# A change to a kernel

A Trainium2 kernel in Tile for eight cores. Each change is traced through the code before it is run; then its result is given, and at the end why.

## The inputs

From the reference program:

~~~python
kernel_name = 'mk_decoder_preln_d1_seqx_r4_874529'
~~~

The reference program's inputs, by name, type and shape, before any split over the cores:

~~~text
x: bfloat16 [2, 1024, 256]
ctx_1024: bfloat16 [2, 77, 256]
L0_attn_g1: bfloat16 [256]
L0_attn_Wq: bfloat16 [1024, 256]
L0_attn_Wkv: bfloat16 [128, 256]
L0_attn_Wout: bfloat16 [256, 1024]
L0_attn_g2: bfloat16 [256]
L0_xattn_W_q: bfloat16 [256, 256]
L0_xattn_b_q: bfloat16 [256]
L0_xattn_W_k: bfloat16 [256, 256]
L0_xattn_b_k: bfloat16 [256]
L0_xattn_W_v: bfloat16 [256, 256]
L0_xattn_b_v: bfloat16 [256]
L0_xattn_W_out: bfloat16 [256, 256]
L0_xattn_b_out: bfloat16 [256]
L0_ffn_w_router: bfloat16 [256, 4]
L0_ffn_w_v: bfloat16 [4, 256, 2048]
L0_ffn_w_proj: bfloat16 [4, 1024, 256]
~~~

## The kernel

This version passes the check below. Lines that stand in the diff are not repeated here, as marked.

~~~python
import math
import concourse.bass as bass
import concourse.tile as tile
from concourse import masks, mybir
A = mybir.AluOpType
AF = mybir.ActivationFunctionType
BF = mybir.dt.bfloat16
F32 = mybir.dt.float32
X = mybir.AxisListType.X
EPS = 1e-5
def bc(ap, axis, n):
    sh = list(ap.shape)
    sh[axis] = n
    return ap.broadcast_to(sh)
def input_shard_spec():
    return {"x": ("core_a", None, None), "ctx_1024": ("core_a", None, None)}
def kernel(tc, ins, outs):
    nc = tc.nc
    out = outs[0]
    pid = nc.partition_id()
    j = nc.snap(pid % 4) if hasattr(nc, "snap") else pid % 4
# ... lines 22 to 220 stand in the diff
                    n_ = 128 - lo
                    sp = big()
                    for par in range(2):
                        T.matmul(sp[:, par * 512:par * 512 + 4 * n_].rearrange("p (m q) -> p m q", m=4),
# ... lines 225 to 270 stand in the diff
                             start=(o == 0 and t == 0), stop=True, skip_group_check=True)
            k2 = c.tile([128, 2, 77], BF, name="k2")
            for o in range(2):
# ... lines 274 to 281 stand in the diff
                    pu = big()
                    for hh in range(2):
                        T.matmul(pu[:, hh * 512:hh * 512 + 308], lhsT=wx["q"][:, o, t * 128:(t + 1) * 128],
# ... lines 285 to 336 stand in the diff
                    for tt in range(2):
# ... lines 338 to 347 stand in the diff
            o2 = w.tile([128, 16, 16], BF, name="o2")
# ... lines 349 to 407 stand in the diff
            cc.remote_dma_broadcast_einops(every[:], y[:].rearrange("p a b -> p (a b)"), remote_sem=recv,
                                           repeat="R p f -> S p R f")
            cc.wait_inc(recv, 16, acquire=[every[:]])
        ov = out[:].rearrange("b (t p j) d -> p b j t d", t=2, p=128, j=4)
        for b in range(2):
            for jj in range(4):
                nc.sync.dma_start(out=ov[:, b, jj], in_=every[:, b * 4 + jj, :].rearrange("p (t d) -> p t d", t=2))
~~~

## The check

Each version is built for the chip and then run in the instruction-level simulator with its race detector on. The run must end, and the outputs must be finite and agree with the reference within bounds. A version can fail by a data race, a semaphore race, a deadlock, NaN or inf, wrong values, a read of memory that it has not written, or a refusal by the build. The simulator fills memory that was never written with NaN and refuses most reads of bytes that still belong to an earlier tile. Tile gives a tile its slot at its first write; tiles of one tag take their slots in the order in which the code first writes them, while other ready work may be reordered; a deadlock over slots is found when the kernel is built. The race detector takes semaphore waits and drains, with what follows from them, as order. Queue order serves between TensorE's matmuls and transposes, except in the row-tile case below; on another engine it does not order a compute instruction's write after an earlier compute instruction's read, whatever the distance. It also counts as data races, when nothing orders them, two engines on one PSUM bank and 32-partition quadrant, reads included; two matmuls from different row tiles of one tiling mode into one bank and quadrant; and two Pool instructions in which different Q7 cores both read or both write the same 16 partitions, the cores being counted from each operand's start partition. A wait on an engine's compute instruction covers its earlier compute instructions. Most reads of SBUF or PSUM bytes last written under another tensor's name are refused, padding included.

## Change 1, to the kernel above

~~~diff
--- before.py
+++ after.py
@@ -22,199 +22,217 @@
     x, ctx = ins["x"], ins["ctx_1024"]
     V, S, G, T = nc.vector, nc.scalar, nc.gpsimd, nc.tensor
     with tc.sbuf_pool(name="c", bufs=1) as c, tc.sbuf_pool(name="w", bufs=2) as w, \
-            tc.psum_pool(name="ps", bufs=2) as ps:
-        def big(name="S", dt=F32):
-            return ps.tile([128, 1024 if dt == F32 else 2048], dt, name=name, tag="S")
-        def misc(dt=F32, name="misc"):
-            return ps.tile([128, 512 if dt == F32 else 1024], dt, name=name, tag="misc")
-        def acc(dt=F32, name="acc"):
-            return ps.tile([128, 512], dt, name=name, tag="acc")
+            tc.psum_pool(name="ps", bufs=4) as ps:
+        def big(dt=F32):
+            return ps.tile([128, 1024 if dt == F32 else 2048], dt, name="S", tag="S")
+        S.preload_act_table_set("natural_log_exp_and_others")
         xo = c.tile([128, 2, 256], BF, name="xo")
         xk = c.tile([128, 8, 256], BF, name="xk")
         wq = c.tile([128, 8, 256], BF, name="wq")
         wkv = c.tile([128, 256], BF, name="wkv")
         xs = x[0].rearrange("(i j) d -> j i d", j=4)
-        nc.sync.dma_start(out=xo[:], in_=xs[bass.ds(j, 1)].rearrange("j (t p) d -> p (j t) d", p=128))
-        nc.sync.dma_start(out=xk[:], in_=x[0].rearrange("(k p) d -> p k d", p=128))
-        nc.sync.dma_start(out=wkv[:], in_=ins["L0_attn_Wkv"][:, :])
-        nc.sync.dma_start(out=wq[:], in_=ins["L0_attn_Wq"][:].rearrange("(m p) d -> p m d", p=128))
+        xsj = xs[bass.ds(j, 1)].rearrange("j (t p) d -> p (j t) d", p=128)
+        xkv = x[0].rearrange("(k p) d -> p k d", p=128)
+        sy = nc.sync
+        nc.scalar.dma_start(out=wkv[:], in_=ins["L0_attn_Wkv"][:, :])
+        wqv = ins["L0_attn_Wq"][:].rearrange("(m p) d -> p m d", p=128)
+        nc.scalar.dma_start(out=wq[:], in_=wqv)
+        sy.dma_start(out=xk[:, 0:4, :], in_=xkv[:, 0:4, :])
+        sy.dma_start(out=xo[:], in_=xsj)
         g1 = c.tile([128, 2], BF, name="g1")
-        nc.sync.dma_start(out=g1[:], in_=ins["L0_attn_g1"][:].rearrange("(t p) -> p t", p=128), )
+        sy.dma_start(out=g1[:], in_=ins["L0_attn_g1"][:].rearrange("(t p) -> p t", p=128), )
+        sy.dma_start(out=xk[:, 4:8, :], in_=xkv[:, 4:8, :])
         wout = c.tile([128, 2, 1024], BF, name="wout")
-        nc.sync.dma_start(out=wout[:], in_=ins["L0_attn_Wout"][:].rearrange("(t p) d -> p t d", p=128))
+        sy.dma_start(out=wout[:], in_=ins["L0_attn_Wout"][:].rearrange("(t p) d -> p t d", p=128))
+        cx = c.tile([77, 256], BF, name="cx")
+        sy.dma_start(out=cx[:], in_=ctx[0])
+        wx = {}
+        for n in ("k", "q", "v", "out"):
+            wx[n] = c.tile([128, 2, 256], BF, name="wx" + n)
+            sy.dma_start(out=wx[n][:], in_=ins["L0_xattn_W_" + n][:].rearrange("(t p) d -> p t d", p=128))
+        bq = c.tile([128, 2], BF, name="bq")
+        sy.dma_start(out=bq[:], in_=ins["L0_xattn_b_q"][:].rearrange("(t p) -> p t", p=128))
+        bk = c.tile([128, 2], BF, name="bk")
+        sy.dma_start(out=bk[:], in_=ins["L0_xattn_b_k"][:].rearrange("(t p) -> p t", p=128))
+        bvb = c.tile([77, 256], BF, name="bvb")
+        sy.dma_start(out=bvb[:], in_=bc(ins["L0_xattn_b_v"][:].unsqueeze(0), 0, 77))
         g2b = c.tile([128, 256], BF, name="g2b")
-        nc.sync.dma_start(out=g2b[:], in_=bc(ins["L0_attn_g2"][:].unsqueeze(0), 0, 128))
-        cx = c.tile([77, 256], BF, name="cx")
-        nc.scalar.dma_start(out=cx[:], in_=ctx[0])
-        wx = {}
-        for n in ("q", "k", "v", "out"):
-            wx[n] = c.tile([128, 2, 256], BF, name="wx" + n)
-            nc.scalar.dma_start(out=wx[n][:], in_=ins["L0_xattn_W_" + n][:].rearrange("(t p) d -> p t d", p=128))
-        bq = c.tile([128, 2], BF, name="bq")
-        nc.scalar.dma_start(out=bq[:], in_=ins["L0_xattn_b_q"][:].rearrange("(t p) -> p t", p=128))
-        bk = c.tile([128, 2], BF, name="bk")
-        nc.scalar.dma_start(out=bk[:], in_=ins["L0_xattn_b_k"][:].rearrange("(t p) -> p t", p=128))
-        bvb = c.tile([77, 256], BF, name="bvb")
-        nc.scalar.dma_start(out=bvb[:], in_=bc(ins["L0_xattn_b_v"][:].unsqueeze(0), 0, 77))
+        sy.dma_start(out=g2b[:], in_=bc(ins["L0_attn_g2"][:].unsqueeze(0), 0, 128))
         bob = c.tile([128, 256], BF, name="bob")
-        nc.scalar.dma_start(out=bob[:], in_=bc(ins["L0_xattn_b_out"][:].unsqueeze(0), 0, 128))
+        sy.dma_start(out=bob[:], in_=bc(ins["L0_xattn_b_out"][:].unsqueeze(0), 0, 128))
         wr = c.tile([128, 2, 4], BF, name="wr")
-        nc.scalar.dma_start(out=wr[:], in_=ins["L0_ffn_w_router"][:].rearrange("(t p) e -> p t e", p=128))
+        sy.dma_start(out=wr[:], in_=ins["L0_ffn_w_router"][:].rearrange("(t p) e -> p t e", p=128))
         wv, wp = [], []
         for e in range(4):
             t_ = c.tile([128, 2, 2048], BF, name=f"wv{e}")
-            nc.sync.dma_start(out=t_[:], in_=ins["L0_ffn_w_v"][e].rearrange("(t p) h -> p t h", p=128))
+            sy.dma_start(out=t_[:], in_=ins["L0_ffn_w_v"][e].rearrange("(t p) h -> p t h", p=128))
             wv.append(t_)
             t_ = c.tile([128, 8, 256], BF, name=f"wp{e}")
-            nc.sync.dma_start(out=t_[:], in_=ins["L0_ffn_w_proj"][e].rearrange("(t p) h -> p t h", p=128))
+            sy.dma_start(out=t_[:], in_=ins["L0_ffn_w_proj"][e].rearrange("(t p) h -> p t h", p=128))
             wp.append(t_)
         ident = c.tile([128, 128], BF, name="ident")
         masks.make_identity(nc, ident[:])
         jt = c.tile([128, 32], F32, name="jt")
-        nc.gpsimd.iota(jt[:], pattern=[[4, 32]], base=0, channel_multiplier=-1,
-                       allow_small_or_imprecise_dtypes=True)
+        G.iota(jt[:], pattern=[[4, 32]], base=0, channel_multiplier=-1, allow_small_or_imprecise_dtypes=True)
+        epsb = c.tile([128, 1], F32, name="epsb")
+        G.memset(epsb[:], EPS)
+        eps2 = c.tile([128, 1], F32, name="eps2")
+        G.memset(eps2[:], EPS * EPS)
+        mhalf = c.tile([128, 1], F32, name="mhalf")
+        G.memset(mhalf[:], -0.5)
         sel = c.tile([128, 2], BF, name="sel")
         G.memset(sel[:], 0.0)
         G.memset(sel[0:64, 0:1], 1.0)
         G.memset(sel[64:128, 1:2], 1.0)
+        E16 = c.tile([16, 1024], BF, name="E16")
+        V.memset(E16[:], 1.0)
+        G.affine_select(out=E16[:], in_=E16[:], pattern=[[1, 1024]], compare_op=A.is_ge, fill=0.0, base=0, channel_multiplier=-64)
+        G.affine_select(out=E16[:], in_=E16[:], pattern=[[-1, 1024]], compare_op=A.is_ge, fill=0.0, base=63, channel_multiplier=64)
         bm = c.tile([128, 8], BF, name="bm")
         G.memset(bm[:], 1.0)
         G.affine_select(out=bm[:], in_=bm[:], pattern=[[-16, 8]], compare_op=A.is_ge, fill=0.0, base=0, channel_multiplier=1)
         G.affine_select(out=bm[:], in_=bm[:], pattern=[[16, 8]], compare_op=A.is_ge, fill=0.0, base=15, channel_multiplier=-1)
-        E16 = c.tile([16, 1024], BF, name="E16")
-        G.memset(E16[:], 1.0)
-        G.affine_select(out=E16[:], in_=E16[:], pattern=[[1, 1024]], compare_op=A.is_ge, fill=0.0, base=0, channel_multiplier=-64)
-        G.affine_select(out=E16[:], in_=E16[:], pattern=[[-1, 1024]], compare_op=A.is_ge, fill=0.0, base=63, channel_multiplier=64)
         iota4 = c.tile([128, 4], F32, name="iota4")
         G.iota(iota4[:], pattern=[[1, 4]], base=0, channel_multiplier=0, allow_small_or_imprecise_dtypes=True)
-        epsb = c.tile([128, 1], F32, name="epsb")
-        G.memset(epsb[:], EPS)
-        eps2 = c.tile([128, 1], F32, name="eps2")
-        G.memset(eps2[:], EPS * EPS)
-        jcol_i = c.tile([128, 1], mybir.dt.int32, name="jcol_i")
-        jcol = c.tile([128, 1], F32, name="jcol")
+        vaug = c.tile([128, 8, 65], BF, name="vaug")
+        V.memset(vaug[:], 1.0)
         mask = c.tile([128, 32], BF, name="mask")
         thr = c.tile([128, 4, 32], F32, name="thr")
         for jj in range(4):
             V.tensor_scalar(thr[:, jj, :], jt[:], float(jj), 0.0, A.add, A.is_ge)
         V.tensor_copy(mask[:], thr[:, bass.ds(j, 1), :].rearrange("p a b -> p (a b)"))
-        def stats(src_, mv, n=128):
+        ptiles = {}
+        for d in range(4):
+            ptiles[d] = [c.tile([128, 8, 128], BF, name=f"P{d}_{b}") for b in range(4 if d == 0 else 2)]
+            for t_ in ptiles[d]:
+                if d:
+                    V.memset(t_[:, :, 0:32 * d], 0.0)
+        lg = []
+        for t in range(2):
+            t_ = c.tile([128, 8], F32, name=f"lg{t}")
+            V.memset(t_[:], -3.0e38)
+            lg.append(t_)
+        def stats(src_, mv):
             st = w.tile([128, 6], F32, name="st", bufs=4)
-            V.bn_stats(st[:n], src_)
-            V.bn_aggr(mv, st[:n])
-        def rstd(dst, var, k=1.0, bias=epsb, n=128):
-            S.activation(dst, var, AF.Ln, bias=bias[:n], scale=k)
+            V.bn_stats(st[:], src_)
+            V.bn_aggr(mv, st[:])
+        def rstd_act(dst, var, k=1.0, bias=epsb):
+            S.activation(dst, var, AF.Ln, bias=bias[:], scale=k)
             S.activation(dst, dst, AF.Exp, scale=-0.5)
+        def rstd(dst, var):
+            ve = w.tile([128, 1], F32, name="ve")
+            V.tensor_scalar(ve[:], var, EPS, None, A.add)
+            G.tensor_tensor(dst, ve[:], mhalf[:], A.pow)
+        def cp(eng, d, s_):
+            if eng is S:
+                S.copy(d, s_)
+            else:
+                eng.tensor_copy(d, s_)
+        def transp(dst, blocks, eng):
+            for b0 in range(0, len(blocks), 8):
+                bl = blocks[b0:b0 + 8]
+                pt = big(BF)
+                for n_, (b, k) in enumerate(bl):
+                    T.transpose(pt[:, n_ * 128:n_ * 128 + k], b, ident[:k, :k])
+                cp(eng, dst[:, b0 * 128:(b0 + len(bl)) * 128], pt[:, :len(bl) * 128])
         mv = c.tile([128, 10, 2], F32, name="mv")
         rx = c.tile([128, 10], F32, name="rx")
+        g1f = c.tile([128, 2], F32, name="g1f")
         xnT = c.tile([128, 2, 1024], BF, name="xnT")
         xoT = c.tile([128, 2, 256], BF, name="xoT")
+        wkvT = c.tile([128, 2, 128], BF, name="wkvT")
+        wqT = c.tile([128, 2, 1024], BF, name="wqT")
+        khT = c.tile([128, 1024], BF, name="khT")
+        qh = c.tile([128, 8, 256], BF, name="qh")
+        woutT = c.tile([128, 8, 256], BF, name="woutT")
         def src(i):
             return xo[:, i, :] if i < 2 else xk[:, i - 2, :]
-        for grp in ((0, 1), (2, 3, 4, 5), (6, 7, 8, 9)):
+        def ln_group(grp):
+            lo, hi = grp[0], grp[-1] + 1
             for i in grp:
                 stats(src(i), mv[:, i, :])
-            lo, hi = grp[0], grp[-1] + 1
-            rstd(rx[:, lo:hi], mv[:, lo:hi, 1], 1.0 + EPS, eps2)
-            pt = big(dt=BF)
+            rstd_act(rx[:, lo:hi], mv[:, lo:hi, 1], 1.0 + EPS, eps2)
+            pt = big(BF)
             for n_, i in enumerate(grp):
-                xn = w.tile([128, 256], BF, name="xn", bufs=3)
+                xn = w.tile([128, 256], BF, name="xn", bufs=4)
                 V.tensor_scalar(xn[:], src(i), mv[:, i, 0:1], rx[:, i:i + 1], A.subtract, A.mult)
                 for t in range(2):
                     o = (t * len(grp) + n_) * 128
                     T.transpose(pt[:, o:o + 128], xn[:, t * 128:(t + 1) * 128], ident[:])
             for t in range(2):
                 n_ = len(grp) * 128
-                d = xoT[:, t, :] if lo == 0 else xnT[:, t, (lo - 2) * 128:(hi - 2) * 128]
-                V.tensor_scalar(d, pt[:, t * n_:(t + 1) * n_], g1[:, t:t + 1], None, A.mult)
-        def transp(dst, blocks, eng=None):
-            for b0 in range(0, len(blocks), 8):
-                bl = blocks[b0:b0 + 8]
-                pt = misc(BF)
-                for n_, (b, k) in enumerate(bl):
-                    T.transpose(pt[:, n_ * 128:n_ * 128 + k], b, ident[:k, :k])
-                nc.any.tensor_copy(dst[:, b0 * 128:(b0 + len(bl)) * 128], pt[:, :len(bl) * 128])
-        wkvT = c.tile([128, 2, 128], BF, name="wkvT")
-        transp(wkvT[:].rearrange("p a b -> p (a b)"), [(wkv[:, t * 128:(t + 1) * 128], 128) for t in range(2)])
-        wqT = c.tile([128, 2, 1024], BF, name="wqT")
-        transp(wqT[:].rearrange("p a b -> p (a b)"),
-               [(wq[:, m, t * 128:(t + 1) * 128], 128) for t in range(2) for m in range(8)])
-        khT = c.tile([128, 1024], BF, name="khT")
-        vaug = c.tile([128, 8, 65], BF, name="vaug")
-        G.memset(vaug[:], 1.0)
-        for grp in range(2):
-            pk = acc()
+                d = xoT[:, t, lo * 128:hi * 128] if lo < 2 else xnT[:, t, (lo - 2) * 128:(hi - 2) * 128]
+                S.activation(d, pt[:, t * n_:(t + 1) * n_], AF.Copy, scale=g1f[:, t:t + 1])
+        def kv_group(grp):
+            pk = big()
             for n_ in range(4):
                 kb = grp * 4 + n_
                 for t in range(2):
                     T.matmul(pk[:, n_ * 128:(n_ + 1) * 128], lhsT=xnT[:, t, kb * 128:(kb + 1) * 128], rhs=wkvT[:, t, :],
                              start=(n_ == 0 and t == 0), stop=True, skip_group_check=True)
-            pkv = pk[:].rearrange("p (n two d) -> p n two d", n=4, two=2)
+            pkv = pk[:, 0:512].rearrange("p (n two d) -> p n two d", n=4, two=2)
             sq = w.tile([128, 4, 64], F32, name="sq")
             S.activation(sq[:], pkv[:, :, 0, :], AF.Square)
             ss = w.tile([128, 4], F32, name="ss")
             V.tensor_reduce(ss[:], sq[:], X, A.add)
             V.tensor_scalar(ss[:], ss[:], 1e-24, None, A.max)
             S.activation(ss[:], ss[:], AF.Ln)
-            S.activation(ss[:], ss[:], AF.Exp, scale=-0.5)
-            V.tensor_scalar(ss[:], ss[:], 4.0, None, A.mult)
+            S.activation(ss[:], ss[:], AF.Exp, scale=-0.5, bias=ln4[:])
             kh = w.tile([128, 4, 2, 64], BF, name="kh")
             for dup in range(2):
                 V.tensor_tensor(kh[:, :, dup, :], pkv[:, :, 0, :], bc(ss[:].unsqueeze(2), 2, 64), A.mult)
-            V.tensor_copy(vaug[:, grp * 4:grp * 4 + 4, 0:64], pkv[:, :, 1, :])
-            transp(khT[:, grp * 512:(grp + 1) * 512], [(kh[:, n_].rearrange("p a b -> p (a b)"), 128) for n_ in range(4)])
-        qh = c.tile([128, 8, 256], BF, name="qh")
-        qraw = c.tile([128, 8, 256], BF, name="qraw")
-        ssq = misc()
-        for mm in range(0, 8, 4):
+            S.copy(vaug[:, grp * 4:grp * 4 + 4, 0:64], pkv[:, :, 1, :])
+            transp(khT[:, grp * 512:(grp + 1) * 512],
+                   [(kh[:, n_].rearrange("p a b -> p (a b)"), 128) for n_ in range(4)], S)
+        def q_tile(t):
             pq = big()
-            for n_ in range(4):
-                m = mm + n_
-                for t in range(2):
-                    T.matmul(pq[:, n_ * 256:(n_ + 1) * 256], lhsT=wqT[:, t, m * 128:(m + 1) * 128], rhs=xoT[:, t, :],
-                             start=(t == 0 and n_ % 2 == 0), stop=True, skip_group_check=True)
-            qr = qraw[:, mm:mm + 4, :].rearrange("p a b -> p (a b)")
-            V.tensor_copy(qr, pq[:])
-            sq2 = w.tile([128, 4, 256], BF, name="sq2")
+            for m in range(8):
+                for tt in range(2):
+                    T.matmul(pq[:, m * 128:(m + 1) * 128], lhsT=wqT[:, tt, m * 128:(m + 1) * 128],
+                             rhs=xoT[:, tt, t * 128:(t + 1) * 128],
+                             start=(tt == 0 and m % 4 == 0), stop=True, skip_group_check=True)
+            sq2 = w.tile([128, 8, 128], BF, name="sq2")
             S.activation(sq2[:].rearrange("p a b -> p (a b)"), pq[:], AF.Square)
-            for n_ in range(4):
-                for t in range(2):
-                    T.matmul(ssq[:, t * 16 + (mm + n_) * 2:t * 16 + (mm + n_) * 2 + 2], lhsT=sq2[:, n_, t * 128:(t + 1) * 128],
-                             rhs=sel[:], start=(mm == 0 and n_ == 0 and t == 0), stop=True, skip_group_check=True)
-        rq = c.tile([128, 32], F32, name="rq")
-        rqb = c.tile([128, 32], BF, name="rqb")
-        V.tensor_scalar(rq[:], ssq[:, 0:32], 1e-24 / 256.0, None, A.max)
-        S.activation(rq[:], rq[:], AF.Ln)
-        S.activation(rq[:], rq[:], AF.Exp, scale=-0.5)
-        V.tensor_scalar(rqb[:], rq[:], 4.0, None, A.mult)
-        rT = c.tile([16, 256], BF, name="rT")
-        prt = misc(BF)
-        for t in range(2):
-            T.transpose(prt[0:16, t * 128:(t + 1) * 128], rqb[:, t * 16:(t + 1) * 16], ident[:])
-        V.tensor_copy(rT[:], prt[0:16, 0:256])
-        for t in range(2):
+            qr = w.tile([128, 8, 128], BF, name="qr")
+            V.tensor_copy(qr[:].rearrange("p a b -> p (a b)"), pq[:])
+            ssq = big()
+            for m in range(8):
+                T.matmul(ssq[:, 2 * m:2 * m + 2], lhsT=sq2[:, m, :], rhs=sel[:], start=(m == 0), stop=True,
+                         skip_group_check=True)
+            rq = w.tile([128, 16], F32, name="rq")
+            V.tensor_scalar(rq[:], ssq[:, 0:16], 1e-24 / 256.0, None, A.max)
+            S.activation(rq[:], rq[:], AF.Ln)
+            rqb = w.tile([128, 16], BF, name="rqb")
+            S.activation(rqb[:], rq[:], AF.Exp, scale=-0.5, bias=ln4[:])
+            prt = big(BF)
+            T.transpose(prt[0:16, 0:128], rqb[:], ident[:])
+            rT = w.tile([16, 128], BF, name="rT")
+            V.tensor_copy(rT[:], prt[0:16, 0:128])
             pr = big()
             for m in range(8):
                 T.matmul(pr[:, m * 128:(m + 1) * 128], lhsT=E16[:, m * 128:(m + 1) * 128],
-                         rhs=rT[:, t * 128:(t + 1) * 128], start=(m % 4 == 0), stop=True, skip_group_check=True)
-            V.tensor_tensor(qh[:, :, t * 128:(t + 1) * 128], pr[:].rearrange("p (m q) -> p m q", m=8),
-                            qraw[:, :, t * 128:(t + 1) * 128], A.mult)
-        woutT = c.tile([128, 8, 256], BF, name="woutT")
-        transp_blocks = [(wout[:, t, kt * 128:(kt + 1) * 128], 128) for kt in range(8) for t in range(2)]
-        transp(woutT[:].rearrange("p a b -> p (a b)"), transp_blocks)
-        ptiles = {}
-        for d in range(4):
-            ptiles[d] = [c.tile([128, 8, 128], BF, name=f"P{d}_{b}") for b in range(3 if d == 0 else 1)]
-            for t_ in ptiles[d]:
-                if d:
-                    G.memset(t_[:], 0.0)
-        cnt = [0]
-        ao = []
+                         rhs=rT[:], start=(m % 4 == 0), stop=True, skip_group_check=True)
+            for mh in range(2):
+                V.tensor_tensor(qh[:, mh * 4:mh * 4 + 4, t * 128:(t + 1) * 128],
+                                pr[:, mh * 512:(mh + 1) * 512].rearrange("p (m q) -> p m q", m=4),
+                                qr[:, mh * 4:mh * 4 + 4, :], A.mult)
+        ln4 = c.tile([128, 1], F32, name="ln4")
+        G.memset(ln4[:], math.log(4.0))
+        V.tensor_copy(g1f[:], g1[:])
+        transp(wkvT[:].rearrange("p a b -> p (a b)"), [(wkv[:, t * 128:(t + 1) * 128], 128) for t in range(2)], S)
+        ln_group((2, 3, 4, 5))
+        ln_group((0,))
+        transp(wqT[:].rearrange("p a b -> p (a b)"),
+               [(wq[:, m, t * 128:(t + 1) * 128], 128) for t in range(2) for m in range(8)], S)
+        kv_group(0)
+        q_tile(0)
+        cnt = {0: 0, 1: 0, 2: 0, 3: 0}
         def attention(t):
             on = c.tile([128, 16, 64], BF, name=f"on{t}")
             for mh in range(2):
-                pv = [acc() for _ in range(2)]
-                kbs = list(range(4 * t + 4))[::-1]
+                pv = big()
+                kbs = list(range(4 * t + 4))
+                kbs = kbs[4 * t:] + kbs[:4 * t]
                 for kb in kbs:
                     d = max(kb - 4 * t, 0)
                     lo = 32 * d
@@ -225,46 +243,46 @@
                                  lhsT=khT[par * 64:par * 64 + 64, kb * 128:(kb + 1) * 128],
                                  rhs=qh[par * 64:par * 64 + 64, mh * 4:mh * 4 + 4, t * 128 + lo:t * 128 + 128],
                                  start=True, stop=True)
-                    if d:
-                        P = ptiles[d][0]
-                    else:
-                        P = ptiles[0][cnt[0] % 3]
-                        cnt[0] += 1
-                    Pv = P[:].rearrange("p (m a) q -> p a m q", a=2)
-                    for par in range(2):
-                        S.activation(Pv[:, par, :, lo:128],
-                                     sp[:, par * 512:par * 512 + 4 * n_].rearrange("p (m q) -> p m q", m=4), AF.Exp)
+                    P = ptiles[d][cnt[d] % len(ptiles[d])]
+                    cnt[d] += 1
+                    Pv = P[:].rearrange("p (a m) q -> p a m q", a=2)
+                    S.activation(P[:, :, lo:128], sp[:].rearrange("p (a f) -> p a f", a=2)[:, :, 0:4 * n_], AF.Exp) \
+                        if d == 0 else \
+                        S.activation(P[:, :, lo:128], sp[:, 0:1024].rearrange("p (a f) -> p a f", a=2)[:, :, 0:4 * n_]
+                                     .rearrange("p a (m q) -> p a m q", m=4), AF.Exp)
                     if kb >= 4 * t:
-                        G.tensor_tensor(P[:, :, lo:lo + 32], P[:, :, lo:lo + 32],
-                                        bc(mask[:].unsqueeze(1), 1, 8), A.mult)
-                    for h in range(8):
-                        T.matmul(pv[h // 4][:, (h % 4) * 65:(h % 4) * 65 + 65], lhsT=P[:, h, :], rhs=vaug[:, kb, :],
-                                 start=(kb == kbs[0] and h % 4 == 0), stop=(kb == kbs[-1]), skip_group_check=True)
-                for g in range(2):
-                    pvv = pv[g][:, 0:260].rearrange("p (h d) -> p h d", h=4)
-                    rl = w.tile([128, 4], F32, name="rl")
-                    V.reciprocal(rl[:], pvv[:, :, 64])
-                    h0 = mh * 8 + g * 4
-                    V.tensor_tensor(on[:, h0:h0 + 4, :], pvv[:, :, 0:64], bc(rl[:].unsqueeze(2), 2, 64), A.mult)
+                        G.tensor_tensor(P[:, :, lo:lo + 32], P[:, :, lo:lo + 32], bc(mask[:].unsqueeze(1), 1, 8), A.mult)
+                    for s_ in range(8):
+                        o = (s_ // 4) * 512 + (s_ % 4) * 65
+                        T.matmul(pv[:, o:o + 65], lhsT=P[:, s_, :], rhs=vaug[:, kb, :],
+                                 start=(kb == kbs[0] and s_ % 4 == 0), stop=(kb == kbs[-1]), skip_group_check=True)
+                pvv = pv[:].rearrange("p (a f) -> p a f", a=2)[:, :, 0:260].rearrange("p a (m d) -> p a m d", m=4)
+                rl = w.tile([128, 2, 4], F32, name="rl")
+                V.reciprocal(rl[:], pvv[:, :, :, 64])
+                onv = on[:].rearrange("p (m a) d -> p a m d", a=2)
+                for par in range(2):
+                    V.tensor_tensor(onv[:, par, mh * 4:mh * 4 + 4, :], pvv[:, par, :, 0:64],
+                                    bc(rl[:, par].unsqueeze(2), 2, 64), A.mult)
             oT = w.tile([128, 8, 128], BF, name="oT")
-            transp(oT[:].rearrange("p a b -> p (a b)"),
-                   [(on[:, 2 * m:2 * m + 2, :].rearrange("p a b -> p (a b)"), 128) for m in range(8)])
-            po = acc()
+            for mh in range(2):
+                transp(oT[:, mh * 4:mh * 4 + 4, :].rearrange("p a b -> p (a b)"),
+                       [(on[:, 2 * m:2 * m + 2, :].rearrange("p a b -> p (a b)"), 128) for m in range(mh * 4, mh * 4 + 4)], V)
+            po = big()
             for m in range(8):
                 T.matmul(po[:, 0:256], lhsT=oT[:, m, :], rhs=woutT[:, m, :], start=(m == 0), stop=(m == 7))
             return po
         def xprep():
             ctxT = c.tile([128, 2, 77], BF, name="ctxT")
-            pt = misc(BF)
+            pt = big(BF)
             for t in range(2):
                 T.transpose(pt[:, t * 128:t * 128 + 77], cx[:, t * 128:(t + 1) * 128], ident[:77, :77])
-            V.tensor_copy(ctxT[:], pt[:].rearrange("p (t k) -> p t k", k=128)[:, 0:2, 0:77])
+            V.tensor_copy(ctxT[:], pt[:, 0:256].rearrange("p (t k) -> p t k", k=128)[:, :, 0:77])
             wT = {}
             for n in ("k", "v", "out"):
                 wT[n] = c.tile([128, 2, 256], BF, name="wT" + n)
                 transp(wT[n][:].rearrange("p a b -> p (a b)"),
-                       [(wx[n][:, o, t * 128:(t + 1) * 128], 128) for t in range(2) for o in range(2)])
-            pk = misc()
+                       [(wx[n][:, o, t * 128:(t + 1) * 128], 128) for t in range(2) for o in range(2)], V)
+            pk = big()
             for o in range(2):
                 for t in range(2):
                     T.matmul(pk[:, o * 77:(o + 1) * 77], lhsT=wT["k"][:, t, o * 128:(o + 1) * 128], rhs=ctxT[:, t, :],
@@ -274,8 +292,7 @@
                 V.tensor_scalar(k2[:, o, :], pk[:, o * 77:(o + 1) * 77], bk[:, o:o + 1], None, A.add)
             kz = c.tile([128, 2, 8, 77], BF, name="kz")
             for o in range(2):
-                G.tensor_tensor(kz[:, o], bc(k2[:, o, :].unsqueeze(1), 1, 8),
-                                bc(bm[:].unsqueeze(2), 2, 77), A.mult)
+                G.tensor_tensor(kz[:, o], bc(k2[:, o, :].unsqueeze(1), 1, 8), bc(bm[:].unsqueeze(2), 2, 77), A.mult)
             U = c.tile([128, 2, 16, 77], BF, name="U")
             for t in range(2):
                 for o in range(2):
@@ -285,52 +302,51 @@
                                  rhs=kz[:, o, hh * 4:hh * 4 + 4, :].rearrange("p a b -> p (a b)"), start=True, stop=True)
                     V.tensor_copy(U[:, t, o * 8:o * 8 + 8, :].rearrange("p (a b) k -> p a (b k)", a=2),
                                   pu[:].rearrange("p (a f) -> p a f", a=2)[:, :, 0:308])
-            pc = misc()
+            pc = big()
             for h in range(16):
                 o = h // 8
                 T.matmul(pc[0:77, h:h + 1], lhsT=kz[:, o, h % 8, :], rhs=bq[:, o:o + 1], start=(h == 0), stop=True,
                          skip_group_check=True)
             ec = c.tile([77, 16], F32, name="ec")
             S.activation(ec[:], pc[0:77, 0:16], AF.Exp, scale=0.25)
-            pv = misc()
+            pv = big()
             for t in range(2):
                 T.matmul(pv[0:77, 0:256], lhsT=ctxT[:, t, :], rhs=wT["v"][:, t, :], start=(t == 0), stop=(t == 1))
             v2 = w.tile([77, 256], F32, name="v2")
             V.tensor_tensor(v2[:], pv[0:77, 0:256], bvb[:], A.add)
             v2a = c.tile([77, 16, 17], BF, name="v2a")
-            V.tensor_tensor(v2a[:, :, 0:16], v2[:].rearrange("p (h d) -> p h d", d=16),
-                            bc(ec[:].unsqueeze(2), 2, 16), A.mult)
-            V.tensor_copy(v2a[:, :, 16], ec[:])
+            G.tensor_tensor(v2a[:, :, 0:16], v2[:].rearrange("p (h d) -> p h d", d=16), bc(ec[:].unsqueeze(2), 2, 16), A.mult)
+            G.tensor_copy(v2a[:, :, 16], ec[:])
             return U, v2a, wT["out"]
-        def ln_T(xsrc, dst):
+        def ln_T(xsrc, dst, eng):
             mvv = w.tile([128, 2], F32, name="mvv")
             stats(xsrc, mvv[:])
             r = w.tile([128, 1], F32, name="rr")
             rstd(r[:], mvv[:, 1:2])
             xn = w.tile([128, 256], BF, name="xn2")
             V.tensor_scalar(xn[:], xsrc, mvv[:, 0:1], r[:], A.subtract, A.mult)
-            pt = misc(BF)
+            pt = big(BF)
             for t in range(2):
                 T.transpose(pt[:, t * 128:(t + 1) * 128], xn[:, t * 128:(t + 1) * 128], ident[:])
-            V.tensor_copy(dst, pt[:, 0:256].rearrange("p (t q) -> p t q", t=2))
+            cp(eng, dst, pt[:, 0:256].rearrange("p (t q) -> p t q", t=2))
             return xn
-        U, v2a, woxT = xprep()
         x2 = c.tile([128, 2, 256], F32, name="x2")
         xeT = c.tile([128, 2, 4, 256], BF, name="xeT")
         def chain(t, po):
             mvv = w.tile([128, 2], F32, name="mvv")
             stats(po[:, 0:256], mvv[:])
+            t1 = w.tile([128, 256], F32, name="t1")
+            V.scalar_tensor_tensor(t1[:], po[:, 0:256], mvv[:, 0:1], g2b[:], A.subtract, A.mult)
             r = w.tile([128, 1], F32, name="rr")
             rstd(r[:], mvv[:, 1:2])
-            t1 = w.tile([128, 256], F32, name="t1")
-            V.scalar_tensor_tensor(t1[:], po[:, 0:256], mvv[:, 0:1], g2b[:], A.subtract, A.mult)
             x1 = w.tile([128, 256], F32, name="x1")
             V.scalar_tensor_tensor(x1[:], t1[:], r[:], xo[:, t, :], A.mult, A.add)
             x1b = w.tile([128, 256], F32, name="x1b")
             G.tensor_tensor(x1b[:], x1[:], bob[:], A.add)
             xnT2 = w.tile([128, 2, 128], BF, name="xnT2")
-            ln_T(x1[:], xnT2[:])
+            ln_T(x1[:], xnT2[:], V)
             P2 = w.tile([77, 16, 128], BF, name="P2")
+            pv = big()
             for o in range(2):
                 sp = big()
                 for h in range(8):
@@ -338,10 +354,9 @@
                         T.matmul(sp[0:77, h * 128:(h + 1) * 128], lhsT=U[:, tt, o * 8 + h, :], rhs=xnT2[:, tt, :],
                                  start=(h % 4 == 0 and tt == 0), stop=True, skip_group_check=True)
                 S.activation(P2[:, o * 8:o * 8 + 8, :].rearrange("p a b -> p (a b)"), sp[0:77, :], AF.Exp, scale=0.25)
-            pv = acc()
-            for h in range(16):
-                T.matmul(pv[:, h * 17:(h + 1) * 17], lhsT=P2[:, h, :], rhs=v2a[:, h, :], start=(h == 0), stop=True,
-                         skip_group_check=True)
+                for h in range(o * 8, o * 8 + 8):
+                    T.matmul(pv[:, h * 17:(h + 1) * 17], lhsT=P2[:, h, :], rhs=v2a[:, h, :], start=(h == 0), stop=True,
+                             skip_group_check=True)
             pvv = pv[:, 0:272].rearrange("p (h d) -> p h d", d=17)
             rl = w.tile([128, 16], F32, name="rl2")
             V.reciprocal(rl[:], pvv[:, :, 16])
@@ -349,59 +364,70 @@
             V.tensor_tensor(o2[:], pvv[:, :, 0:16], bc(rl[:].unsqueeze(2), 2, 16), A.mult)
             o2T = w.tile([128, 2, 128], BF, name="o2T")
             transp(o2T[:].rearrange("p a b -> p (a b)"),
-                   [(o2[:, 8 * q:8 * q + 8, :].rearrange("p a b -> p (a b)"), 128) for q in range(2)])
-            px = acc()
+                   [(o2[:, 8 * q:8 * q + 8, :].rearrange("p a b -> p (a b)"), 128) for q in range(2)], V)
+            px = big()
             for q in range(2):
                 T.matmul(px[:, 0:256], lhsT=o2T[:, q, :], rhs=woxT[:, q, :], start=(q == 0), stop=(q == 1))
             V.tensor_tensor(x2[:, t, :], px[:, 0:256], x1b[:], A.add)
             xnT3 = w.tile([128, 2, 128], BF, name="xnT3")
-            xn3 = ln_T(x2[:, t, :], xnT3[:])
-            pl = misc()
+            xn3 = ln_T(x2[:, t, :], xnT3[:], V)
+            pl = big()
             for tt in range(2):
                 T.matmul(pl[:, 0:4], lhsT=xnT3[:, tt, :], rhs=wr[:, tt, :], start=(tt == 0), stop=(tt == 1))
-            lg = w.tile([128, 8], F32, name="lg")
-            V.memset(lg[:], -3.0e38)
-            V.tensor_copy(lg[:, 0:4], pl[:, 0:4])
+            V.tensor_copy(lg[t][:, 0:4], pl[:, 0:4])
             mx = w.tile([128, 8], F32, name="mx")
-            V.max(mx[:], lg[:])
+            V.max(mx[:], lg[t][:])
             ix = w.tile([128, 8], mybir.dt.uint32, name="ix")
-            V.max_index(ix[:], mx[:], lg[:])
+            V.max_index(ix[:], mx[:], lg[t][:])
             ixf = w.tile([128, 1], F32, name="ixf")
             V.tensor_copy(ixf[:], ix[:, 0:1])
             oh = w.tile([128, 4], F32, name="oh")
             V.tensor_scalar(oh[:], iota4[:], ixf[:], None, A.is_equal)
             D = w.tile([128, 4, 128], BF, name="D")
             V.tensor_tensor(D[:], bc(ident[:].unsqueeze(1), 1, 4), bc(oh[:].unsqueeze(2), 2, 128), A.mult)
+            pm = big()
             for tt in range(2):
-                pm = misc()
-                T.matmul(pm[:], lhsT=xn3[:, tt * 128:(tt + 1) * 128], rhs=D[:].rearrange("p a b -> p (a b)"),
-                         start=True, stop=True)
-                nc.any.tensor_copy(xeT[:, tt, :, t * 128:(t + 1) * 128], pm[:].rearrange("p (e q) -> p e q", e=4))
-        for t in range(2):
-            po = attention(t)
-            chain(t, po)
-        py = [acc() for _ in range(2)]
-        for e in range(4):
-            hT = w.tile([128, 8, 256], BF, name="hT")
-            for u in range(4):
-                pg = big()
-                for half in range(2):
-                    for n_ in range(2):
-                        col = half * 1024 + (u * 2 + n_) * 128
-                        for tt in range(2):
-                            T.matmul(pg[:, half * 512 + n_ * 256:half * 512 + (n_ + 1) * 256],
-                                     lhsT=wv[e][:, tt, col:col + 128], rhs=xeT[:, tt, e, :],
-                                     start=(n_ == 0 and tt == 0), stop=True, skip_group_check=True)
-                sg = w.tile([128, 512], BF, name="sg")
-                S.activation(sg[:], pg[:, 0:512], AF.Silu)
-                V.tensor_tensor(hT[:, u * 2:u * 2 + 2, :].rearrange("p a b -> p (a b)"), pg[:, 512:1024], sg[:], A.mult)
-            for t in range(2):
+                T.matmul(pm[:, tt * 512:(tt + 1) * 512], lhsT=xn3[:, tt * 128:(tt + 1) * 128],
+                         rhs=D[:].rearrange("p a b -> p (a b)"), start=True, stop=True)
+            for tt in range(2):
+                cp((V, S)[tt], xeT[:, tt, :, t * 128:(t + 1) * 128],
+                   pm[:, tt * 512:(tt + 1) * 512].rearrange("p (e q) -> p e q", e=4))
+        y = c.tile([128, 2, 256], BF, name="y")
+        def moe(t):
+            tok = slice(t * 128, (t + 1) * 128)
+            for e in range(4):
+                hT = w.tile([128, 8, 128], BF, name="hT")
+                for u in range(2):
+                    pg = big()
+                    for half in range(2):
+                        for n_ in range(4):
+                            col = half * 1024 + (u * 4 + n_) * 128
+                            for tt in range(2):
+                                T.matmul(pg[:, half * 512 + n_ * 128:half * 512 + (n_ + 1) * 128],
+                                         lhsT=wv[e][:, tt, col:col + 128], rhs=xeT[:, tt, e, tok],
+                                         start=(n_ == 0 and tt == 0), stop=True, skip_group_check=True)
+                    th = w.tile([128, 512], BF, name="th")
+                    S.activation(th[:], pg[:, 0:512], AF.Tanh, scale=0.5)
+                    sg = w.tile([128, 512], BF, name="sg")
+                    V.scalar_tensor_tensor(sg[:], th[:], 1.0, pg[:, 0:512], A.add, A.mult)
+                    V.tensor_tensor(hT[:, u * 4:u * 4 + 4, :].rearrange("p a b -> p (a b)"), pg[:, 512:1024], sg[:], A.mult)
+                py = big()
                 for k in range(8):
-                    T.matmul(py[t][:, 0:256], lhsT=hT[:, k, t * 128:(t + 1) * 128], rhs=wp[e][:, k, :],
-                             start=(e == 0 and k == 0), stop=(e == 3 and k == 7))
-        y = c.tile([128, 2, 256], BF, name="y")
-        for t in range(2):
-            V.tensor_tensor(y[:, t, :], py[t][:, 0:256], x2[:, t, :], A.add)
+                    T.matmul(py[:, 0:256], lhsT=hT[:, k, :], rhs=wp[e][:, k, :], start=(k == 0), stop=(k == 7))
+                V.scalar_tensor_tensor(y[:, t, :] if e == 3 else x2[:, t, :], py[:, 0:256], 0.5, x2[:, t, :], A.mult, A.add)
+        po = attention(0)
+        U, v2a, woxT = xprep()
+        transp(woutT[:].rearrange("p a b -> p (a b)"),
+               [(wout[:, t, kt * 128:(kt + 1) * 128], 128) for kt in range(8) for t in range(2)], V)
+        ln_group((1,))
+        ln_group((6, 7, 8, 9))
+        kv_group(1)
+        q_tile(1)
+        chain(0, po)
+        po = attention(1)
+        chain(1, po)
+        moe(0)
+        moe(1)
         every = c.tile([128, 8, 512], BF, name="every")
         with tc.collective(replica_groups=[list(range(8))], shared_outs=[every[:]], sems=1) as cc:
             (recv,) = cc.sems
~~~

### Trace

1. The hunks in order, without judgement.
 - Pools: `ps` goes from `bufs=2` with tags S, misc and acc to `bufs=4` with the single tag S. An act table preload is added.
 - Loads: `wkv` and `wq` move to the scalar queue and the rest to sync; `xk` is split in two.
 - Constants: `epsb`, `eps2`, `E16`, `vaug` are reordered, partly to V; `mhalf` is new; `ptiles` become 4+2+2+2; `lg` becomes two persistent tiles.
 - Helpers: `rstd_act`, `rstd` with Pool `A.pow`, `cp`, `transp(dst, blocks, eng)`, `ln_group`, `kv_group`, `q_tile`; `g1f` and `ln4` are new.
 - Attention: `pv` is one two-bank tile, P is parity-major, one Exp covers both parities, and the kb order is changed.
 - xprep and chain: tags become S, some work goes to Pool, and the PV matmuls interleave with `sp`.
 - MoE: per token tile, Tanh replaces Silu, and accumulation is in `x2`.
 - Call order at the end: `attention(0)`, `xprep()`, `transp(woutT...)`, `ln_group((1,))`, `ln_group((6, 7, 8, 9))`, `kv_group(1)`, `q_tile(1)`, `chain(0, po)`, and so on.

2. PSUM space. `big` is 1024 fp32 = 4096 bytes, or 2048 bf16 = 4096 bytes: two 2 KiB banks. Four buffers take 16 KiB, the whole of a partition, and no other tag remains. It fits exactly.

3. Do four slots deadlock? In `attention`, `pv` takes one slot for a mh pass and the `sp` tiles share three; each `sp` is released after its Exp. After it, `po` holds one slot from `attention(0)` until `chain(0, po)` has read it through `stats` and `t1`. Between them, xprep, transp, ln_group, kv_group and q_tile have at most two live at once: `pq` dies after Square and the copy, then `ssq`, `prt`, `pr` follow. In `chain`, `pv` is first written after the first `sp`, since its matmul comes after the Exp. Three slots suffice, so no cycle is seen.

4. Accumulation flags with the two-bank `pv`. Slots s_=0..3 sit at columns 0..259 in bank 0, and s_=4..7 at 512..771 in bank 1. Start is at s_%4==0 on the first kb only, so each bank gets one clearing matmul and the other groups find clear bits and overwrite. That is the first idiom the Trainium skill's PSUM page gives. `pq` starts at m=0 and m=4 with tt=0, again one per bank. `pg` starts at n_=0, tt=0 for each half: one per bank. In `po` and `py` a single group holds the bank.

5. Index algebra of P. The score matmul for parity par writes column par*512 + m*n_ + q, and P slot s_ = par*4+m. `onv` by `(m a)` puts parity a and index mh*4+m at head 2*(mh*4+m)+a, which matches `on[:, 2*m:2*m+2]` in the transposes, where m runs over `range(mh * 4, mh * 4 + 4)`. Consistent. The Exp output has shape [128, 8, 128] and its input [128, 2, 512] at d=0, then [128, 8, n_] against [128, 2, 4, n_]. Element counts agree (1024 and 8*n_), and both streams run in the same order. Whether the builder demands equal shapes is not shown.

6. Which values are live before `attention(0)`? Its kbs for t=0 are 0, 1, 2, 3. `khT` columns 0..511 come from `kv_group(0)`, which uses `xnT` 0..511 from `ln_group((2, 3, 4, 5))`. `qh[:, :, 0:128]` comes from `q_tile(0)`, which reads `xoT[:, tt, 0:128]` from `ln_group((0,))`. `vaug` is memset, then filled for blocks 0..3. For P with d=1, columns 0..31 are zeroed by memset and 32..127 by the Exp; d=2 and d=3 likewise. `ln4` and `g1f` are written before the first helper call.

7. One remaining operand of `attention(0)` is the output projection weight. The code is `T.matmul(po[:, 0:256], lhsT=oT[:, m, :], rhs=woutT[:, m, :], ...)`, run for m=0..7 inside `attention`. Who writes `woutT` first? The tile is made by `woutT = c.tile([128, 8, 256], BF, name="woutT")`, which writes nothing. The removed lines `transp_blocks = ...` and `transp(woutT[:]..., transp_blocks)` stood before the first attention. The only write now is `transp(woutT[:].rearrange("p a b -> p (a b)"), ... V)`, two statements after `po = attention(0)`.

8. Can reordering by the scheduler rescue it? Dependencies come from the traced access history: the eight matmuls are recorded as reads with no prior write, and the later copies become writes after those reads. The copies must therefore follow the matmuls. For m=0 the matmul wants columns 0..255 of `woutT`, which no instruction has filled. The DMA into `wout` fills a different tile. `woutT` also has no slot yet, since a slot comes with the first write. For t=1 the order would be right; for t=0 it is wrong on every schedule.

9. Is there any earlier alias? `c` has `bufs=1` and the tag `woutT` is used once, so no other tile supplies those bytes. The read is of never-written memory; if it were let through, NaN would enter `po`, then `x1` and the outputs.

10. The other new places, briefly.
 - `U`, `v2a`, `woxT` are bound before `chain(0, po)` is called.
 - MoE: silu(g) = 0.5·g·(1+tanh(g/2)); `sg` is (th+1)·g and the 0.5 is applied at `py`, so the algebra holds.
 - 4/sqrt is reached by bias ln 4 in the Exp.
 - Pool operands (`v2`, `ec`, `ve`, `mhalf`, `k2`, `bm`) are all in SBUF, so no PSUM access from Pool.
 - Whether Pool takes `A.pow` as a two-tensor op, the Trainium skill does not say.
 - SBUF: P tiles grow by 4 × 2 KiB, `qraw` (4 KiB) goes; the growth is small.

11. Weighing. The certain fault is the read of `woutT` by the first `attention` ahead of its only writer; it occurs on every schedule. Doubts over Exp shapes and `A.pow` are only possibilities. The forecast is a refused or detected read of unwritten memory, with NaN its downstream sign only if the read itself were allowed.

Verdict before the run: it reads memory that it has not written, or goes out of bounds (chance of passing: 4 in 100).

### Result

The version read memory that it had not written, or went out of bounds.

~~~text
concourse.bass_interp.WorkerFailure: Worker process crashed during simulation: 1 (exit code 1), 2 (exit code 1), 3 (exit code 1), 4 (exit code 1), 5 (exit code 1), 6 (exit code 1), 7 (exit code 1), 8 (exit code 1)
Worker 1 raised RuntimeError: Attempt to read data for sbuf tensor woutT_243 (id: 64) accessed memory that's uninitialized
(The other workers' errors are in this exception's `raised`, and on stderr.)
~~~

## Trying a fix

Step 7 found this fault: `woutT_243`, reported uninitialized by Worker 1, is the `rhs` of the eight `po` matmuls in `attention(0)`, while its only writer is called two statements later. All eight workers crashed. The writer has to be traced before those matmuls.

~~~diff
--- before.py
+++ after.py
@@ -416,8 +416,8 @@
                     T.matmul(py[:, 0:256], lhsT=hT[:, k, :], rhs=wp[e][:, k, :], start=(k == 0), stop=(k == 7))
                 V.scalar_tensor_tensor(y[:, t, :] if e == 3 else x2[:, t, :], py[:, 0:256], 0.5, x2[:, t, :], A.mult, A.add)
+        transp(woutT[:].rearrange("p a b -> p (a b)"),
+               [(wout[:, t, kt * 128:(kt + 1) * 128], 128) for kt in range(8) for t in range(2)], V)
         po = attention(0)
         U, v2a, woxT = xprep()
-        transp(woutT[:].rearrange("p a b -> p (a b)"),
-               [(wout[:, t, kt * 128:(kt + 1) * 128], 128) for kt in range(8) for t in range(2)], V)
         ln_group((1,))
         ln_group((6, 7, 8, 9))
~~~

Both batches of eight transposes and their copies now fill all 2048 columns of `woutT` before `attention(0)` reads them. The helper's two tiles of tag S are free after their copies, before `pv` is needed, so four slots still serve, and no SBUF is added. The remaining risk is a second fault in code the crash kept from running: `A.pow` on Pool, the new `chain` and `moe`. Their algebra and written ranges look sound, so passing is likely. Chance of passing: 86 in 100.

The patched version passed the check.

The run confirms that the call order was the fault, and that a second fault, the risk left open in the forecast, did not show; the version was not run on a chip. The patch cures the fault. It gives up the change's placing of the `woutT` transposes behind `attention(0)`: their PSUM tiles of tag S now come first. By the code, the call could also stand inside `attention`, for t = 0, just before `po = big()` (not run).

## Why change 1 failed

The rule is that bytes must be written before they are read. It comes from the code's order and the message: Tile derives its order from the accesses as the code makes them, so a read traced first has no producer to wait for. In the kernel before the change, the transposes of `transp_blocks` stood ahead of the loop over `attention(t)`. A chip would be harmed as well, since the code has the matmul use whatever SBUF holds there instead of the weights (not run).

The trace in hindsight. The forecast before the first run was right, and by the right cause. Steps 7 and 8 decided it and hold: one asked who writes the tile first, the other showed that no reordering could place the copies ahead of the reads. Step 5 left open whether the Exp operands need equal shapes, and step 10 whether Pool takes `A.pow` on two tensors; both lines stand unchanged in the patched version, so the build and the simulator accept them, which settles nothing about a chip. The trace named no second fault, and the patched version showed none.

To carry over. When a change moves a tile's preparation past a call so that other work can start earlier, list every tile that the call's body reads, down to its last matmul, and check that each has its writer earlier in the code.
